# A change to a kernel

A Trainium2 kernel in raw Bass. Each change is traced through the code before it is run; then its result is given, and at the end why.

## The inputs

From the reference program:

~~~python
kernel_name = 'mk_gnn_ffn_d1_gnn_r8_b538a9'
_drawn_inputs = setup_inputs
def setup_inputs(seed: int=0):
    np.random.seed(seed)
    _w = jnp.asarray
    def _rec_inputs():
        import jax
        import jax.numpy as jnp
        _gk = jax.random.key(seed)
        x = -6.415e-05 + 1 * jax.random.normal(jax.random.fold_in(_gk, 1), (2500, 512), jnp.float32)
        src = jax.random.randint(jax.random.fold_in(_gk, 2), (80000,), 0, 2500, jnp.int32)
        dst = jax.random.randint(jax.random.fold_in(_gk, 3), (80000,), 0, 2500, jnp.int32)
        _o = jnp.argsort(dst, stable=True)
        src = src[_o]
        dst = dst[_o]
        return (x, src, dst)
    x, src, dst = _rec_inputs()
    def _L0_gnn_setup():
        import jax, jax.numpy as jnp
        import numpy as np
        N_NODES = 2500
        key = jax.random.key(seed)
        ks = jax.random.split(key, 6)
        d = 512
        E = 80000
        x = jax.random.normal(ks[0], (N_NODES, d), dtype=jnp.float32)
        edge_index = jax.random.randint(ks[1], (2, E), 0, N_NODES, dtype=jnp.int64)
        s = 1.0 / np.sqrt(d)
        W1 = jax.random.uniform(ks[2], (d, d), jnp.float32, -s, s)
        b1 = jax.random.uniform(ks[3], (d,), jnp.float32, -s, s)
        W2 = jax.random.uniform(ks[4], (d, d), jnp.float32, -s, s)
        b2 = jax.random.uniform(ks[5], (d,), jnp.float32, -s, s)
        return {'x': x, 'edge_index': edge_index, 'W1': W1, 'b1': b1, 'W2': W2, 'b2': b2}
    _L0_gnn_all = _L0_gnn_setup()
    _L0_gnn_in = {k: v for k, v in _L0_gnn_all.items() if k in ('W1', 'b1', 'W2', 'b2')}
    del _L0_gnn_all
    def _L0_ffn_setup():
        import jax, jax.numpy as jnp
        import numpy as np
        B, L, D, H, E, K = (8, 1024, 512, 256, 8, 2)
        SCALE = 0.02
        key = jax.random.key(seed)
        ks = jax.random.split(key, 6)
        return {'x': jax.random.normal(ks[0], (B, L, D), dtype=jnp.float32), 'Wg': jax.random.normal(ks[1], (D, E), dtype=jnp.float32) * SCALE, 'W1': jax.random.normal(ks[2], (E, D, H), dtype=jnp.float32) * SCALE, 'b1': jax.random.normal(ks[3], (E, H), dtype=jnp.float32) * SCALE, 'W2': jax.random.normal(ks[4], (E, H, D), dtype=jnp.float32) * SCALE, 'b2': jax.random.normal(ks[5], (E, D), dtype=jnp.float32) * SCALE}
    _L0_ffn_all = _L0_ffn_setup()
    _L0_ffn_in = {k: v for k, v in _L0_ffn_all.items() if k in ('Wg', 'W1', 'b1', 'W2', 'b2')}
    del _L0_ffn_all
    return {'x': x, 'src': src, 'dst': dst, 'L0_gnn_W1': _L0_gnn_in['W1'], 'L0_gnn_b1': _L0_gnn_in['b1'], 'L0_gnn_W2': _L0_gnn_in['W2'], 'L0_gnn_b2': _L0_gnn_in['b2'], 'L0_ffn_Wg': _L0_ffn_in['Wg'], 'L0_ffn_W1': _L0_ffn_in['W1'], 'L0_ffn_b1': _L0_ffn_in['b1'], 'L0_ffn_W2': _L0_ffn_in['W2'], 'L0_ffn_b2': _L0_ffn_in['b2']}
def setup_inputs(seed=0):
    import zlib
    import numpy as np
    out = dict(_drawn_inputs(seed))
    spreads = {}
    factors = {'L0_gnn_b1': 8.0, 'L0_gnn_b2': 3.601, 'L0_ffn_b1': 36.336, 'L0_ffn_b2': 6.562}
    for name, (base, spread) in spreads.items():
        noise = np.random.default_rng([zlib.crc32(name.encode()), seed]).standard_normal(out[name].shape)
        drawn = base * np.exp(spread * noise) if base else spread * noise
        out[name] = jnp.asarray(drawn.astype(out[name].dtype))
    for name, factor in factors.items():
        out[name] = (out[name] * factor).astype(out[name].dtype)
    return out
~~~

## The kernel

This version passes the check below. Parts that the changes do not touch are left out, as marked.

~~~python
from contextlib import ExitStack
import concourse.bass as bass
from concourse import mybir
F32 = mybir.dt.float32
F32R = mybir.dt.float32r
F16 = mybir.dt.float16
BF16 = mybir.dt.bfloat16
I32 = mybir.dt.int32
U32 = mybir.dt.uint32
ALU = mybir.AluOpType
ACT = mybir.ActivationFunctionType
AX = mybir.AxisListType
N, D, E = 2500, 512, 80000
P = 125
T = N // P
KC = D // 128
CH = 128
NCH = E // CH
CPP = NCH // P
W = 20
NW = N // W
MW = W * T
KS = 7
KP = 8
ROWS = 640
G = 5
GN = N // G
WG = NW // G
PARTS = 5
WP = WG // PARTS
TP = T // PARTS
LOOK = 6
RING = 4
NE, H, HC = 8, 256, 2
FAR = -1.0e6
EPS = 1e-5
ROUND = 12582912.0
def gnn_moe(nc, x, src, dst, gW1, gb1, gW2, gb2, Wg, eW1, eb1, eW2, eb2, out):
    ctx = ExitStack()
    with ctx:
        def sem(name):
            return ctx.enter_context(nc.semaphore(name))
        def allocator(stack):
            return lambda name, shape, dt: stack.enter_context(nc.sbuf_tensor(name, shape, dt))
        edge_rows = nc.dram_tensor("edge_rows", [ROWS, 2 * CH], F32).ap()
        spans_d = nc.dram_tensor("spans_d", [2, NCH], F32).ap()
        x2_d = nc.dram_tensor("x2_d", [N, D], F32).ap()
        xt_d = nc.dram_tensor("xt_d", [N, D], F32).ap()
        keep = allocator(ctx)
        eps_t = keep("eps_t", [128, 1], F32)
        ident = keep("ident", [128, 128], F32)
        iota_e = keep("iota_e", [P, NE], F32)
        graph = ExitStack()
        sb = allocator(graph)
        xn_hi = sb("xn_hi", [P, T, D], F16)
        xn_lo = sb("xn_lo", [P, T, D], F16)
        counts = sb("counts", [128, 2, T, GN], BF16)
        gather = ExitStack()
        slot_rows = allocator(gather)("slot_rows", [NW, KS, 2 * CH], F32)
        gather.close()
        hot_key = sb("hot_key", [128, RING, KS, MW], F16)
        hot_lo = sb("hot_lo", [128, RING, 128, KP], F16)
        W1_hi, W1_lo, W2_hi, W2_lo = (sb(n, [128, KC, D], F32R) for n in ("W1_hi", "W1_lo", "W2_hi", "W2_lo"))
        b1_col = sb("b1_col", [128, KC], F32)
        b2_row = sb("b2_row", [P, D], F32)
        key_w = sb("key_w", [128, KS, NW], F32)
        lo_w = sb("lo_w", [128, NW, KP], F16)
        iota_key = sb("iota_key", [128, MW], F16)
        iota_lo = sb("iota_lo", [128, 128, KP], F16)
        win_base = sb("win_base", [128, NW], F32)
        self_row = sb("self_row", [128, 255], F16)
        self_cols = sb("self_cols", [128, MW], F16)
        early = ExitStack()
        sb = allocator(early)
        x_in = sb("x_in", [P, 4, D], F32)
        xn = sb("xn", [P, 2, D], F32)
# ... lines 77 to 79 left out
        rstd1 = sb("rstd1", [P, T], F32)
        W_raw = sb("W_raw", [128, KC, D], F32)
        dst_i = sb("dst_i", [P, CPP * CH], I32)
        src_i = sb("src_i", [P, CPP * CH], I32)
        edge_a = sb("edge_a", [P, CPP, CH], F32)
        edge_rows_sb = sb("edge_rows_sb", [P, CPP, 2, CH], F32)
        pad_rows = sb("pad_rows", [ROWS - NCH, 2 * CH], F32)
        spans = sb("spans", [P, 2, CPP], F32)
        spans_b = sb("spans_b", [NW, 2, NCH], F32)
        hit = sb("hit", [NW, 2, NCH], F32)
        chunk_up = sb("chunk_up", [NW, NCH], F32)
        chunk_down = sb("chunk_down", [NW, NCH], F32)
        win_lo = sb("win_lo", [NW, 1], F32)
        win_hi = sb("win_hi", [NW, 1], F32)
        first = sb("first", [NW, 2], F32)
        slot_iota = sb("slot_iota", [NW, KS], F32)
        slot_i = sb("slot_i", [NW, KS], I32)
        early.close()
        late = ExitStack()
        sb = allocator(late)
        hT_hi = sb("hT_hi", [128, KC, GN], F32R)
        hT_lo = sb("hT_lo", [128, KC, GN], F32R)
        h1 = sb("h1", [128, 2, GN], F32)
        h1_hi = sb("h1_hi", [128, KC, GN], F32R)
        h1_lo = sb("h1_lo", [128, KC, GN], F32R)
        x_res = sb("x_res", [P, 2, D], F32)
        x2 = sb("x2", [P, 2, D], F32)
        xt = sb("xt", [P, 2, D], F32)
# ... lines 108 to 110 left out
        rstd2 = sb("rstd2", [P, 2], F32)
        late.close()
        graph.close()
        ffn = ExitStack()
        sb = allocator(ffn)
# ... lines 116 to 132 left out
        scoreT = sb("scoreT", [NE, 4, P], F32)
        he = sb("he", [128, HC, GN], F32)
        he_hi = sb("he_hi", [128, HC, GN], F32R)
        he_lo = sb("he_lo", [128, HC, GN], F32R)
        acc = sb("acc", [P, 4, D], F32)
        ffn.close()
        psum = ctx.enter_context(nc.psum_tensor("psum", [128, 8, 512], F32))
        WIN, AGG, SM = 0, 2, 6
        names = ("dst_in src_in x_in_a x_in_b x_in_c x_in_d w1_in w2_in small_in tables spans_out spans_in rows_out gathered "
                 "stats_ready std_ready xn_ready xn_hi_ready xn_lo_ready x_used "
                 "w_split w_raw_used idx_ready rows_turned rows_used hot_ready win_done counts_ready agg_done "
                 "hT_hi_ready hT_ready mlp1_done relu_ready h1_split mlp2_done x2_ready std2_ready xt_ready "
                 "res_in_a res_in_b res_sum x2_out_a x2_out_b dve_step act_step pool_step "
                 "ew_in_a ew_in_b ew_split xt_in_a xt_in_b turned xT_hi_ready xT_ready gated exp_ready score_ready scoreT_done scoreT_ready "
                 "base_done base_added gate_done spans_ready keys_ready up_done gelu_ready he_split down_done summed x2_in out_done out_done_b").split()
        S = {n: sem(n) for n in names}
        block = ctx.enter_context(nc.Block())
        x_tiles = x.rearrange("(p t) d -> p t d", t=T)
        x_in_sems = [S["x_in_a"], S["x_in_b"], S["x_in_c"], S["x_in_d"]]
        res_in = [S["res_in_a"], S["res_in_b"]]
        x2_out = [S["x2_out_a"], S["x2_out_b"]]
        ew_in = [S["ew_in_a"], S["ew_in_b"]]
        xt_ins = [S["xt_in_a"], S["xt_in_b"]]
        def stepper(eng, s):
            count = [0]
            def step(ins):
                ins.then_inc(s, 1)
                count[0] += 1
                eng.wait_ge(s, count[0])
            return step
        def mlp1_chunks(part):
            return {0: (0, 1), 1: (2, 3)}.get(part, ())
        def mlp2_tiles(part):
            return {3: (0, 1), 4: (2, 3)}.get(part, ())
        @block.sync
        def _(sp):
            sp.dma_start(dst_i[:], dst.rearrange("(p e) -> p e", p=P)).then_inc(S["dst_in"], 16)
            sp.dma_start(src_i[:], src.rearrange("(p e) -> p e", p=P)).then_inc(S["src_in"], 16)
            for t in range(T):
                if t == 4:
                    sp.wait_ge(S["spans_ready"], 1)
                    sp.dma_start(spans_d.rearrange("a (p c) -> p a c", p=P), spans[:]).then_inc(S["spans_out"], 16)
                    sp.wait_ge(S["tables"], 1)
                    sp.dma_start(edge_rows[NCH:ROWS, :], pad_rows[:]).then_inc(S["rows_out"], 16)
                    sp.wait_ge(S["keys_ready"], 1)
                    sp.dma_start(edge_rows[0:NCH, :].rearrange("(p c) e -> p (c e)", p=P),
                                 edge_rows_sb[:].rearrange("p c a e -> p (c a e)")).then_inc(S["rows_out"], 16)
                    sp.wait_ge(S["spans_out"], 16)
                    sp.dma_start(spans_b[:], spans_d.rearrange("(o a) c -> o a c", o=1).broadcast_to([NW, 2, NCH])).then_inc(S["spans_in"], 16)
                if t >= 4:
                    sp.wait_ge(S["xn_ready"], t - 3)
                sp.dma_start(x_in[:, t % 4], x_tiles[:, t]).then_inc(x_in_sems[t % 4], 16)
            for g in range(G):
                for q in range(4):
                    n = 4 * g + q
                    rows = slice(n * P, (n + 1) * P)
                    sp.wait_ge(S["xt_ready"], n + 1)
                    sp.dma_start(x2_d[rows, :], x2[:, q % 2]).then_inc(x2_out[q % 2], 16)
                    sp.dma_start(xt_d[rows, :], xt[:, q % 2]).then_inc(x2_out[q % 2], 16)
            for b in range(2):
                sp.wait_ge(x2_out[b], 32 * 2 * G)
            sp.dma_start(Wg_raw[:], Wg.rearrange("(k p) e -> p k e", p=128)).then_inc(S["small_in"], 16)
            for e in range(2 * NE):
                if e >= 2:
                    sp.wait_ge(S["ew_split"], e - 1)
                v = (eW1[e // 2].rearrange("(k p) h -> p k h", p=128) if e % 2 == 0
                     else eW2[e // 2].rearrange("(k p) h -> p k h", p=128))
                sp.dma_start(e_raw[:, e % 2].rearrange("p (k h) -> p k h", k=v.shape[1]), v).then_inc(ew_in[e % 2], 16)
            for n in range(T):
                g, q = divmod(n, 4)
                if n >= 2:
                    sp.wait_ge(S["turned"], n - 1)
                sp.dma_start(xt_in[:, n % 2], xt_d[n * P:(n + 1) * P, :]).then_inc(xt_ins[n % 2], 16)
                if q == 3:
                    if g >= 1:
                        sp.wait_ge(S["summed"], 4 * NE * g)
                        sp.dma_start(out.rearrange("(g q p) d -> g p q d", g=G, q=4)[g - 1], acc[:]).then_inc(S["out_done"], 16)
                        sp.wait_ge(S["out_done"], 16 * g)
                    sp.dma_start(acc[:], x2_d.rearrange("(g q p) d -> g p q d", g=G, q=4)[g]).then_inc(S["x2_in"], 16)
            sp.wait_ge(S["summed"], 4 * NE * G)
            sp.dma_start(out.rearrange("(g q p) d -> g p q d", g=G, q=4)[G - 1], acc[:]).then_inc(S["out_done"], 16)
            sp.wait_ge(S["out_done"], 16 * G)
        @block.gpsimd
        def _(pool):
            step = stepper(pool, S["pool_step"])
            small = dict(allow_small_or_imprecise_dtypes=True)
            pool.iota(chunk_up[:], pattern=[[1, NCH]], base=1, channel_multiplier=0, **small)
            pool.iota(chunk_down[:], pattern=[[-1, NCH]], base=NCH, channel_multiplier=0, **small)
            pool.iota(win_lo[:], pattern=[[0, 1]], base=0, channel_multiplier=W, **small)
            pool.iota(win_hi[:], pattern=[[0, 1]], base=W - 1, channel_multiplier=W, **small)
            pool.iota(slot_iota[:], pattern=[[1, KS]], base=0, channel_multiplier=0, **small)
            pool.memset(pad_rows[:, 0:CH], FAR)
            pool.memset(pad_rows[:, CH:2 * CH], -1.0).then_inc(S["tables"], 1)
            pool.memset(ident[:], 0.0)
            pool.memset(eps_t[:], EPS)
            pool.iota(iota_e[:], pattern=[[1, NE]], base=0, channel_multiplier=0, **small)
            pool.memset(lo_w[:], -1.0)
            pool.memset(self_row[:], 0.0)
            step(pool.memset(self_cols[:], 0.0))
            pool.affine_select(out=ident[:], in_=ident[:], compare_op=ALU.not_equal, fill=1.0, base=0,
                               pattern=[[-1, 128]], channel_multiplier=1)
            pool.affine_select(out=self_row[:], in_=self_row[:], compare_op=ALU.not_equal, fill=1.0, base=127,
                               pattern=[[-1, 255]], channel_multiplier=1000)
            cols = self_cols[:].rearrange("p (w h) -> p w h", w=W)
            pool.affine_select(out=cols, in_=cols, compare_op=ALU.not_equal, fill=1.0, base=0,
                               pattern=[[1, W], [-1, T]], channel_multiplier=0)
            pool.iota(iota_key[:], pattern=[[1, MW]], base=0, channel_multiplier=0, **small)
            pool.iota(iota_lo[:], pattern=[[1, 128], [0, KP]], base=0, channel_multiplier=0, **small)
            pool.iota(win_base[:], pattern=[[MW, NW]], base=0, channel_multiplier=0, **small).then_inc(S["tables"], 1)
            def low_parts(a, b):
                for t in range(a, b):
                    pool.wait_ge(S["xn_hi_ready"], t + 1)
                    pool.tensor_tensor(xn_lo[:, t], xn[:, t % 2], xn_hi[:, t], ALU.subtract).then_inc(S["xn_lo_ready"], 1)
            low_parts(0, LOOK)
            pool.wait_ge(S["idx_ready"], 1)
            pool.wait_ge(S["rows_out"], 32)
            for k in range(KS):
                pool.indirect_dma_start(out=slot_rows[:, k], out_offset=None, in_=edge_rows[:, :],
                                        in_offset=bass.IndirectOffsetOnAxis(ap=slot_i[:, k:k + 1], axis=0),
                                        bounds_check=ROWS - 1).then_inc(S["gathered"], 16)
            low_parts(LOOK, T)
            for n, (hi, lo, s) in enumerate(((W1_hi, W1_lo, S["w1_in"]), (W2_hi, W2_lo, S["w2_in"]))):
                pool.wait_ge(s, 16)
                step(pool.tensor_copy(hi[:], W_raw[:]))
                pool.tensor_tensor(lo[:], W_raw[:], hi[:].bitcast(F32), ALU.subtract).then_inc(S["w_split"], 1)
            for g in range(G):
                for m in range(KC):
                    pool.wait_ge(S["relu_ready"], 4 * g + m + 1)
                    if m == 0 and g >= 1:
                        pool.wait_ge(S["mlp2_done"], 4 * g)
                    step(pool.tensor_copy(h1_hi[:, m], h1[:, m % 2]))
                    pool.tensor_tensor(h1_lo[:, m], h1[:, m % 2], h1_hi[:, m].bitcast(F32), ALU.subtract)\
                        .then_inc(S["h1_split"], 1)
                for q in range(4):
                    pool.wait_ge(res_in[q % 2], 16 * (2 * g + q // 2 + 1))
                    pool.tensor_tensor(x_res[:, q % 2], x_res[:, q % 2], b2_row[:], ALU.add).then_inc(S["res_sum"], 1)
            for e in range(2 * NE):
                hi, lo = ((eW1_hi, eW1_lo) if e % 2 == 0 else (eW2_hi, eW2_lo))
                pool.wait_ge(ew_in[e % 2], 16 * (e // 2 + 1))
                hv, lv = (v[:, e // 2].rearrange("p k h -> p (k h)") for v in (hi, lo))
                step(pool.tensor_copy(hv, e_raw[:, e % 2]))
                pool.tensor_tensor(lv, e_raw[:, e % 2], hv.bitcast(F32), ALU.subtract).then_inc(S["ew_split"], 1)
        @block.scalar
        def _(act):
            step = stepper(act, S["act_step"])
            for n, (raw, s) in enumerate(((gW1, S["w1_in"]), (gW2, S["w2_in"]))):
# ... lines 279 to 281 left out
                if n == 0:
                    act.dma_start(b1_col[:], gb1.rearrange("(k p) -> p k", p=128), allow_slow_non_contiguous=True).then_inc(S["small_in"], 16)
                    act.dma_start(b2_row[:], gb2.rearrange("(o n) -> o n", o=1).broadcast_to([P, D])).then_inc(S["small_in"], 16)
                    act.wait_ge(S["tables"], 2)
                    for t in range(T):
                        act.wait_ge(S["stats_ready"], t + 1)
                        act.activation(std1[:, t:t + 1], mv1[:, t, 1:2], ACT.Sqrt, bias=eps_t[0:P, 0:1]).then_inc(S["std_ready"], 1)
                        if t >= 1:
                            act.wait_ge(S["xn_ready"], t)
                            act.activation(xn_hi[:, t - 1], xn[:, (t - 1) % 2], ACT.Copy).then_inc(S["xn_hi_ready"], 1)
                    act.wait_ge(S["xn_ready"], T)
                    act.activation(xn_hi[:, T - 1], xn[:, (T - 1) % 2], ACT.Copy).then_inc(S["xn_hi_ready"], 1)
            def load_residual(g, q):
                n = 4 * g + q
                if n >= 2:
                    act.wait_ge(S["x2_ready"], n - 1)
                act.dma_start(x_res[:, q % 2], x[n * P:(n + 1) * P, :]).then_inc(res_in[q % 2], 16)
            def std2s(g, tiles):
                for q in tiles:
                    act.wait_ge(S["x2_ready"], 4 * g + q + 1)
                    act.activation(std2[:, q % 2:q % 2 + 1], mv2[:, q % 2, 1:2], ACT.Sqrt, bias=eps_t[0:P, 0:1])\
                       .then_inc(S["std2_ready"], 1)
                    if q < 2:
                        load_residual(g, q + 2)
            for it in range(G + 3):
                g = it - 2
                for part in range(PARTS):
                    if 0 <= g < G and part == 0:
                        if g == 0:
                            act.wait_ge(S["w_split"], 2)
                        act.wait_ge(S["agg_done"], g + 1)
                        for c in range(KC):
                            if c == 0 and g >= 1:
                                act.wait_ge(S["mlp1_done"], 4 * g)
                            act.activation(hT_hi[:, c], psum[:, AGG + c, 0:GN], ACT.Copy).then_inc(S["hT_hi_ready"], 1)
                    if part == 0 and 0 <= g - 1 < G:
                        std2s(g - 1, (2, 3))
                    if part == 4 and 0 <= g < G:
                        std2s(g, (0, 1))
                    for j in range(WP):
                        if it < G:
                            w = WG * it + WP * part + j
                            act.wait_ge(S["win_done"], w + 1)
                            if part == 0 and j == 0 and it >= 2:
                                act.wait_ge(S["agg_done"], it - 1)
                            place = W * (WP * part + j)
                            act.activation(counts[:, it % 2, :, place:place + W],
                                           psum[:, WIN + j % 2, 0:MW].rearrange("p (w h) -> p h w", w=W),
                                           ACT.Copy).then_inc(S["counts_ready"], 1)
                    if 0 <= g < G:
                        for m in mlp1_chunks(part):
# ... lines 333 to 340 left out
            for g in range(G):
# ... lines 342 to 352 left out
                if g == 0:
                    act.dma_start(eb1_col[:], eb1.rearrange("e (k p) -> p e k", p=128), allow_slow_non_contiguous=True).then_inc(S["small_in"], 16)
                    act.dma_start(eb2_sb[:], eb2[:, :]).then_inc(S["small_in"], 16)
                    act.wait_ge(S["small_in"], 80)
# ... lines 357 to 368 left out
        def _(dve):
# ... lines 370 to 374 left out
            dve.tensor_reduce(spans[:, 0], dst_v, AX.X, ALU.min)
            dve.tensor_reduce(spans[:, 1], dst_v, AX.X, ALU.max).then_inc(S["spans_ready"], 1)
            dve.wait_ge(S["src_in"], 16)
            step(dve.tensor_scalar(lo_part, src_v, 1.0 / T, 0.5 / T - 0.5, ALU.mult, ALU.add))
            step(dve.tensor_scalar(lo_part, lo_part, ROUND, ROUND, ALU.add, ALU.subtract))
            step(dve.scalar_tensor_tensor(edge_a[:], lo_part, -float(T), src_v, ALU.mult, ALU.add))
            dve.scalar_tensor_tensor(key_part, dst_v, float(T), edge_a[:], ALU.mult, ALU.add).then_inc(S["keys_ready"], 1)
            def normalise(t):
                dve.wait_ge(x_in_sems[t % 4], 16 * (t // 4 + 1))
                step(dve.bn_stats(stat1[:, t], x_in[:, t % 4]))
                dve.bn_aggr(mv1[:, t], stat1[:, t]).then_inc(S["stats_ready"], 1)
            def normalise_end(t):
                dve.wait_ge(S["std_ready"], t + 1)
                step(dve.reciprocal(rstd1[:, t:t + 1], std1[:, t:t + 1]))
                if t >= 2:
                    dve.wait_ge(S["xn_lo_ready"], t - 1)
                ins = dve.tensor_scalar(xn[:, t % 2], x_in[:, t % 4], mv1[:, t, 0:1], rstd1[:, t:t + 1],
                                        ALU.subtract, ALU.mult)
                ins.then_inc(S["xn_ready"], 1)
            def find_windows():
                dve.wait_ge(S["tables"], 1)
                dve.wait_ge(S["spans_in"], 16)
                step(dve.tensor_scalar(hit[:, 0], spans_b[:, 0], win_hi[:], None, ALU.is_le))
                step(dve.scalar_tensor_tensor(hit[:, 0], spans_b[:, 1], win_lo[:], hit[:, 0], ALU.is_ge, ALU.mult))
                step(dve.tensor_tensor(hit[:, 1], hit[:, 0], chunk_down[:], ALU.mult))
                step(dve.tensor_reduce(first[:, 0:1], hit[:, 1], AX.X, ALU.max))
                step(dve.tensor_scalar(first[:, 1:2], first[:, 0:1], -1.0, float(NCH), ALU.mult, ALU.add))
                dve.tensor_scalar(slot_i[:], slot_iota[:], first[:, 1:2], None, ALU.add).then_inc(S["idx_ready"], 1)
            def take_rows(k):
                at = 256 * (k % 2)
                dve.tensor_tensor(key_w[:, k], psum[:, AGG + k // 2, at:at + NW], win_base[:], ALU.subtract)
                dve.tensor_copy(lo_w[:, :, k], psum[:, AGG + k // 2, at + 128:at + 128 + NW]).then_inc(S["rows_used"], 1)
            for t in range(T):
                normalise(t)
                if t >= 1:
                    normalise_end(t - 1)
                if t == LOOK:
                    find_windows()
            normalise_end(T - 1)
            dve.wait_ge(S["tables"], 2)
            dve.wait_ge(S["rows_turned"], KS)
            for k in range(KS):
                take_rows(k)
            dve.wait_ge(S["rows_used"], KS)
            def one_hots(w):
                if w >= RING:
                    dve.wait_ge(S["win_done"], w - RING + 1)
                for k in range(KS):
                    dve.tensor_scalar(hot_key[:, w % RING, k], iota_key[:], key_w[:, k, w:w + 1], None, ALU.is_equal)
                dve.tensor_tensor(hot_lo[:, w % RING], iota_lo[:],
                                  lo_w[:, w].rearrange("p (o k) -> p o k", o=1).broadcast_to([128, 128, KP]),
                                  ALU.is_equal).then_inc(S["hot_ready"], 1)
            def split_sums(g):
                if g == 0:
                    dve.wait_ge(S["w_split"], 2)
                for c in range(KC):
                    dve.wait_ge(S["hT_hi_ready"], 4 * g + c + 1)
                    dve.tensor_tensor(hT_lo[:, c], psum[:, AGG + c, 0:GN], hT_hi[:, c].bitcast(F32), ALU.subtract)\
                       .then_inc(S["hT_ready"], 1)
            def residual(g, q):
                n = 4 * g + q
                dve.wait_ge(S["mlp2_done"], n + 1)
                dve.wait_ge(S["res_sum"], n + 1)
                if n >= 2:
                    dve.wait_ge(x2_out[q % 2], 32 * (2 * g + q // 2))
                step(dve.tensor_tensor(x2[:, q % 2], psum[0:P, SM + q % 2, :], x_res[:, q % 2], ALU.add))
                step(dve.bn_stats(stat2[:, q % 2], x2[:, q % 2]))
                dve.bn_aggr(mv2[:, q % 2], stat2[:, q % 2]).then_inc(S["x2_ready"], 1)
            def residual_end(g, q):
                n = 4 * g + q
                dve.wait_ge(S["std2_ready"], n + 1)
                step(dve.reciprocal(rstd2[:, q % 2:q % 2 + 1], std2[:, q % 2:q % 2 + 1]))
                dve.tensor_scalar(xt[:, q % 2], x2[:, q % 2], mv2[:, q % 2, 0:1], rstd2[:, q % 2:q % 2 + 1],
                                  ALU.subtract, ALU.mult).then_inc(S["xt_ready"], 1)
            for it in range(G + 3):
                g = it - 2
# ... lines 451 to 468 left out
            for g in range(G):
                for q in range(4):
                    n = 4 * g + q
                    dve.wait_ge(S["xT_hi_ready"], n + 1)
                    dve.tensor_tensor(xT_lo[:, :, q * P:(q + 1) * P], psum[:, n % 2, 0:4 * P].rearrange("p (c n) -> p c n", c=KC),
                                      xT_hi[:, :, q * P:(q + 1) * P].bitcast(F32), ALU.subtract).then_inc(S["xT_ready"], 1)
                if g == 0:
                    dve.wait_ge(S["small_in"], 48)
                    step(dve.tensor_copy(Wg_hi[:], Wg_raw[:]))
                    dve.tensor_tensor(Wg_lo[:], Wg_raw[:], Wg_hi[:].bitcast(F32), ALU.subtract).then_inc(S["w_split"], 1)
                dve.wait_ge(S["gate_done"], g + 1)
                lg = psum[0:P, 2, 0:4 * NE].rearrange("p (q e) -> p q e", q=4)
# ... lines 481 to 508 left out
                for q in range(4):
                    dve.wait_ge(S["base_done"], 4 * g + q + 1)
                    dve.tensor_tensor(acc[:, q], psum[0:P, 5 + q % 2, :], acc[:, q], ALU.add).then_inc(S["base_added"], 1)
                dve.wait_ge(S["base_added"], 4 * (g + 1))
                for e in range(NE):
                    for m in range(HC):
# ... lines 515 to 518 left out
                        step(dve.tensor_copy(he_hi[:, m], he[:, m]))
                        dve.tensor_tensor(he_lo[:, m], he[:, m], he_hi[:, m].bitcast(F32), ALU.subtract).then_inc(S["he_split"], 1)
                    for q in range(4):
                        n = 4 * (g * NE + e) + q
                        dve.wait_ge(S["down_done"], n + 1)
                        if e:
                            dve.wait_ge(S["summed"], n - 3)
                        dve.scalar_tensor_tensor(acc[:, q], psum[0:P, 5 + q % 2, :], score[:, q, e:e + 1], acc[:, q],
                                                 ALU.mult, ALU.add).then_inc(S["summed"], 1)
        @block.tensor
        def _(pe):
            mm = pe.matmul
            pe.wait_ge(S["tables"], 2)
            pe.wait_ge(S["gathered"], 16 * KS)
            for k in range(KS):
                at = 256 * (k % 2)
                pe.transpose(psum[:, AGG + k // 2, at:at + NW], slot_rows[:, k, 0:CH], ident[0:NW, 0:NW])
                pe.transpose(psum[:, AGG + k // 2, at + 128:at + 128 + NW], slot_rows[:, k, CH:2 * CH], ident[0:NW, 0:NW])\
                  .then_inc(S["rows_turned"], 1)
            def window(w, j):
                free = {0: w, 1: w - 1}.get(j, w - 1)
                if free > 0:
                    pe.wait_ge(S["counts_ready"], free)
                pe.wait_ge(S["hot_ready"], w + 1)
                bank = psum[:, WIN + j % 2, 0:MW]
                mm(bank, self_row[:, 127 - w:255 - w], self_cols[:], start=True, stop=False)
                for k in range(KS):
                    ins = mm(bank, hot_lo[:, w % RING, :, k], hot_key[:, w % RING, k], start=False, stop=(k == KS - 1))
                ins.then_inc(S["win_done"], 1)
            def sums(g, part):
                if part == 0:
                    pe.wait_ge(S["counts_ready"], WG * (g + 1))
                    if g >= 1:
                        pe.wait_ge(S["hT_ready"], 4 * g)
                for t in range(TP * part, TP * part + TP):
                    if g == 0:
                        pe.wait_ge(S["xn_hi_ready"], t + 1)
                        pe.wait_ge(S["xn_lo_ready"], t + 1)
                    for n, half in enumerate((xn_hi, xn_lo)):
                        for c in range(KC):
                            ins = mm(psum[:, AGG + c, 0:GN], half[:, t, c * 128:(c + 1) * 128], counts[0:P, g % 2, t],
                                     start=(t == 0 and n == 0), stop=(t == T - 1 and n == 1))
                if part == PARTS - 1:
                    ins.then_inc(S["agg_done"], 1)
            def mlp1(g, m):
                if m == 0:
                    pe.wait_ge(S["hT_ready"], 4 * (g + 1))
                    pe.wait_ge(S["w_split"], 1)
                if m >= 2:
                    pe.wait_ge(S["relu_ready"], 4 * g + m - 1)
                elif g >= 1:
                    pe.wait_ge(S["x2_ready"], 4 * g + m - 1)
                cols = slice(m * 128, (m + 1) * 128)
                trio = [(W1_hi, hT_hi), (W1_lo, hT_hi), (W1_hi, hT_lo)]
                for k in range(KC):
                    for n, (w_, h_) in enumerate(trio):
                        ins = mm(psum[:, SM + m % 2, 0:GN], w_[:, k, cols], h_[:, k], start=(k == 0 and n == 0),
                                 stop=(k == KC - 1 and n == 2))
                ins.then_inc(S["mlp1_done"], 1)
            def mlp2(g, q):
                if q == 0:
                    pe.wait_ge(S["h1_split"], 4 * (g + 1))
# ... lines 581 to 603 left out
            for g in range(G):
# ... lines 605 to 630 left out
                for q in range(4):
# ... lines 632 to 634 left out
                    elif g >= 1:
                        pe.wait_ge(S["summed"], 4 * NE * g)
                    mm(psum[0:P, 5 + q % 2, :], scoreT[:, q], eb2_sb[:], start=True, stop=True).then_inc(S["base_done"], 1)
                for e in range(NE):
                    pe.wait_ge(S["ew_split"], 2 * NE if g else 2 * e + 2)
# ... lines 640 to 664 left out
_INS = ["x", "src", "dst", "L0_gnn_W1", "L0_gnn_b1", "L0_gnn_W2", "L0_gnn_b2",
        "L0_ffn_Wg", "L0_ffn_W1", "L0_ffn_b1", "L0_ffn_W2", "L0_ffn_b2"]
def kernel(**inputs):
# ... lines 668 to 672 left out
    for name in _INS:
        a = _np.ascontiguousarray(inputs[name])
        arrays[f"in_{name}"] = a
        args.append(nc.dram_tensor(f"in_{name}", a.shape, mybir.dt.from_np(a.dtype), kind="ExternalInput").ap())
    args.append(nc.dram_tensor("out_x", (N, D), F32, kind="ExternalOutput").ap())
# ... lines 678 to 681 left out
~~~

## The check

Each version is built for the chip and then run in the instruction-level simulator with its race detector on. The run must end, and the outputs must be finite and agree with the reference within bounds. A version can fail by a data race, a semaphore race, a deadlock, NaN or inf, wrong values, a read of memory that it has not written, or a refusal by the build. The simulator fills memory that was never written with NaN and refuses most reads of bytes that still belong to an earlier tile.

## Change 1, to the kernel above

~~~diff
--- before.py
+++ after.py
@@ -21,6 +21,7 @@
 NW = N // W
 MW = W * T
 KS = 7
+FULL = 255
 KP = 8
 ROWS = 640
 G = 5
@@ -46,17 +47,31 @@
         spans_d = nc.dram_tensor("spans_d", [2, NCH], F32).ap()
         x2_d = nc.dram_tensor("x2_d", [N, D], F32).ap()
         xt_d = nc.dram_tensor("xt_d", [N, D], F32).ap()
+        range_d = nc.dram_tensor("range_d", [1, 2 * NW + 1], I32).ap()
+        counts_d = nc.dram_tensor("counts_d", [2, 128, T, N], BF16).ap()
         keep = allocator(ctx)
         eps_t = keep("eps_t", [128, 1], F32)
         ident = keep("ident", [128, 128], F32)
+        ones = keep("ones", [P, 1], F32)
+        flag_i = keep("flag_i", [1, 1], I32)
+        range_row = keep("range_row", [1, 2 * NW + 1], I32)
         iota_e = keep("iota_e", [P, NE], F32)
         graph = ExitStack()
         sb = allocator(graph)
         xn_hi = sb("xn_hi", [P, T, D], F16)
         xn_lo = sb("xn_lo", [P, T, D], F16)
+        general = ExitStack()
+        gb = allocator(general)
+        key_all = gb("key_all", [128, ROWS], F32)
+        lo_all = gb("lo_all", [128, ROWS], F32)
+        gen_key = gb("gen_key", [128, MW], F16)
+        gen_lo = gb("gen_lo", [128, 128], F16)
+        gen_counts = gb("gen_counts", [128, 2, T, W], BF16)
+        general.close()
         counts = sb("counts", [128, 2, T, GN], BF16)
         gather = ExitStack()
         slot_rows = allocator(gather)("slot_rows", [NW, KS, 2 * CH], F32)
+        dst_next = allocator(gather)("dst_next", [P, 2, CPP * CH], I32)
         gather.close()
         hot_key = sb("hot_key", [128, RING, KS, MW], F16)
         hot_lo = sb("hot_lo", [128, RING, 128, KP], F16)
@@ -92,6 +107,8 @@
         win_lo = sb("win_lo", [NW, 1], F32)
         win_hi = sb("win_hi", [NW, 1], F32)
         first = sb("first", [NW, 2], F32)
+        span_i = sb("span_i", [NW, 2], I32)
+        flaw = sb("flaw", [P, 4], F32)
         slot_iota = sb("slot_iota", [NW, KS], F32)
         slot_i = sb("slot_i", [NW, KS], I32)
         early.close()
@@ -144,6 +161,8 @@
                  "hT_hi_ready hT_ready mlp1_done relu_ready h1_split mlp2_done x2_ready std2_ready xt_ready "
                  "res_in_a res_in_b res_sum x2_out_a x2_out_b dve_step act_step pool_step "
                  "ew_in_a ew_in_b ew_split xt_in_a xt_in_b turned xT_hi_ready xT_ready gated exp_ready score_ready scoreT_done scoreT_ready "
+                 "next_blank next_in flaws_ready flaws_done range_ready range_out range_in gen_turned gen_taken gen_free gen_ready gen_win gen_evac gen_saved "
+                 "gen_half counts_final counts_in agg_main rest_in "
                  "base_done base_added gate_done spans_ready keys_ready up_done gelu_ready he_split down_done summed x2_in out_done out_done_b").split()
         S = {n: sem(n) for n in names}
         block = ctx.enter_context(nc.Block())
@@ -168,6 +187,13 @@
         def _(sp):
             sp.dma_start(dst_i[:], dst.rearrange("(p e) -> p e", p=P)).then_inc(S["dst_in"], 16)
             sp.dma_start(src_i[:], src.rearrange("(p e) -> p e", p=P)).then_inc(S["src_in"], 16)
+            sp.wait_ge(S["next_blank"], 1)
+            row = CPP * CH
+            for n, ahead in enumerate((1, FULL)):
+                sp.dma_start(dst_next[0:P - 1, n], dst[ahead:ahead + (P - 1) * row].rearrange("(p e) -> p e", e=row))\
+                  .then_inc(S["next_in"], 16)
+                sp.dma_start(dst_next[P - 1:P, n, 0:row - ahead], dst[ahead + (P - 1) * row:E].rearrange("(o e) -> o e", o=1))\
+                  .then_inc(S["next_in"], 16)
             for t in range(T):
                 if t == 4:
                     sp.wait_ge(S["spans_ready"], 1)
@@ -182,13 +208,42 @@
                 if t >= 4:
                     sp.wait_ge(S["xn_ready"], t - 3)
                 sp.dma_start(x_in[:, t % 4], x_tiles[:, t]).then_inc(x_in_sems[t % 4], 16)
-            for g in range(G):
-                for q in range(4):
+            sp.wait_ge(S["range_ready"], 2)
+            sp.dma_start(range_d[0, 0:2 * NW].rearrange("(w a) -> w a", a=2), span_i[:]).then_inc(S["range_out"], 16)
+            sp.dma_start(range_d[:, 2 * NW:], flag_i[:]).then_inc(S["range_out"], 16)
+            sp.wait_ge(S["range_out"], 32)
+            sp.dma_start(range_row[:], range_d[:, :]).then_inc(S["range_in"], 16)
+            sp.wait_ge(S["range_in"], 16)
+            flag = sp.value_load(range_row[0:1, 2 * NW:], min_val=0, max_val=1)
+            with sp.If(flag > 0):
+                with sp.Fori(0, NW) as w:
+                    sp.wait_ge(S["gen_evac"], w + 1)
+                    for n in range(2):
+                        sp.dma_start(counts_d[n, :, :, bass.ds(w * W, W)], gen_counts[:, n]).then_inc(S["gen_saved"], 16)
+            def store(g, tiles):
+                for q in tiles:
                     n = 4 * g + q
                     rows = slice(n * P, (n + 1) * P)
                     sp.wait_ge(S["xt_ready"], n + 1)
                     sp.dma_start(x2_d[rows, :], x2[:, q % 2]).then_inc(x2_out[q % 2], 16)
                     sp.dma_start(xt_d[rows, :], xt[:, q % 2]).then_inc(x2_out[q % 2], 16)
+            def group_counts(n, g):
+                return counts[:, g % 2], counts_d[n, :, :, g * GN:(g + 1) * GN]
+            for it in range(G + 3):
+                if 0 <= it - 3:
+                    store(it - 3, (2, 3))
+                if 0 <= it - 2 < G:
+                    store(it - 2, (0, 1))
+                if 0 <= it - 1 < G:
+                    with sp.If(flag > 0):
+                        sp.wait_ge(S["agg_main"], it)
+                        sp.dma_start(*group_counts(1, it - 1)).then_inc(S["rest_in"], 16)
+                if it < G:
+                    sp.wait_ge(S["counts_ready"], WG * (it + 1))
+                    with sp.If(flag > 0):
+                        sp.dma_start(*group_counts(0, it)).then_inc(S["counts_in"], 16)
+                        sp.wait_ge(S["counts_in"], 16 * (it + 1))
+                    sp.sem_inc(S["counts_final"], 1)
             for b in range(2):
                 sp.wait_ge(x2_out[b], 32 * 2 * G)
             sp.dma_start(Wg_raw[:], Wg.rearrange("(k p) e -> p k e", p=128)).then_inc(S["small_in"], 16)
@@ -216,6 +271,9 @@
         def _(pool):
             step = stepper(pool, S["pool_step"])
             small = dict(allow_small_or_imprecise_dtypes=True)
+            pool.memset(dst_next[:, 0], N)
+            pool.memset(dst_next[:, 1], -1).then_inc(S["next_blank"], 1)
+            pool.memset(ones[:], 1.0)
             pool.iota(chunk_up[:], pattern=[[1, NCH]], base=1, channel_multiplier=0, **small)
             pool.iota(chunk_down[:], pattern=[[-1, NCH]], base=NCH, channel_multiplier=0, **small)
             pool.iota(win_lo[:], pattern=[[0, 1]], base=0, channel_multiplier=W, **small)
@@ -400,6 +458,17 @@
                 step(dve.tensor_reduce(first[:, 0:1], hit[:, 1], AX.X, ALU.max))
                 step(dve.tensor_scalar(first[:, 1:2], first[:, 0:1], -1.0, float(NCH), ALU.mult, ALU.add))
                 dve.tensor_scalar(slot_i[:], slot_iota[:], first[:, 1:2], None, ALU.add).then_inc(S["idx_ready"], 1)
+                step(dve.tensor_tensor(hit[:, 1], hit[:, 0], chunk_up[:], ALU.mult))
+                step(dve.tensor_reduce(first[:, 0:1], hit[:, 1], AX.X, ALU.max))
+                step(dve.tensor_copy(span_i[:, 0:1], first[:, 1:2]))
+                step(dve.scalar_tensor_tensor(span_i[:, 1:2], first[:, 1:2], 1.0, first[:, 0:1], ALU.add, ALU.max))
+                step(dve.scalar_tensor_tensor(flaw[:, 0:1], first[:, 1:2], float(KS), first[:, 0:1], ALU.add, ALU.is_lt))
+                dve.wait_ge(S["next_in"], 64)
+                for n, op in enumerate((ALU.is_gt, ALU.is_equal)):
+                    step(dve.tensor_tensor(edge_a[:].rearrange("p c e -> p (c e)"), dst_i[:], dst_next[:, n], op))
+                    step(dve.tensor_reduce(flaw[:, n + 1:n + 2], edge_a[:], AX.XY, ALU.max))
+                step(dve.tensor_reduce(flaw[:, 3:4], flaw[:, 0:3], AX.X, ALU.add))
+                dve.tensor_copy(flaw[:, 0:1], flaw[:, 3:4]).then_inc(S["flaws_ready"], 1)
             def take_rows(k):
                 at = 256 * (k % 2)
                 dve.tensor_tensor(key_w[:, k], psum[:, AGG + k // 2, at:at + NW], win_base[:], ALU.subtract)
@@ -416,6 +485,38 @@
             for k in range(KS):
                 take_rows(k)
             dve.wait_ge(S["rows_used"], KS)
+            dve.wait_ge(S["flaws_done"], 1)
+            dve.tensor_scalar(flag_i[:], psum[0:1, SM, 0:1], 1.0, None, ALU.min).then_inc(S["range_ready"], 2)
+            dve.wait_ge(S["range_in"], 16)
+            flag = dve.value_load(range_row[0:1, 2 * NW:], min_val=0, max_val=1)
+            with dve.If(flag > 0):
+                dve.memset(key_all[:], FAR)
+                step(dve.memset(lo_all[:], -1.0))
+                dve.wait_ge(S["gen_turned"], 1)
+                for n, (table, j) in enumerate((table, j) for table in (key_all, lo_all) for j in range(CPP)):
+                    place = table[:, 0:NCH].rearrange("p (c j) -> p j c", j=CPP)[:, j]
+                    dve.tensor_copy(place, psum[:, AGG + n // 4, 128 * (n % 4):128 * (n % 4) + P]).then_inc(S["gen_taken"], 1)
+                dve.wait_ge(S["gen_taken"], 2 * CPP)
+                visit = dve.alloc_register("dve_visit")
+                dve.reg_mov(visit, 0)
+                with dve.Fori(0, NW) as w:
+                    start = dve.value_load(range_row[0:1, bass.ds(w * 2, 1)], min_val=0, max_val=NCH)
+                    end = dve.value_load(range_row[0:1, bass.ds(w * 2 + 1, 1)], min_val=1, max_val=NCH + 1)
+                    with dve.Fori(start, end) as c:
+                        n = dve.snap(visit, min_val=0, max_val=NW * NCH)
+                        dve.wait_ge(S["gen_free"], n + 1)
+                        dve.tensor_scalar(gen_key[:], iota_key[:], win_base[:, bass.ds(w, 1)], key_all[:, bass.ds(c, 1)],
+                                          ALU.add, ALU.is_equal)
+                        dve.tensor_scalar(gen_lo[:], iota_lo[:, :, 0], lo_all[:, bass.ds(c, 1)], None, ALU.is_equal)\
+                           .then_inc(S["gen_ready"], 1)
+                        dve.reg_add(visit, visit, 1)
+                    dve.wait_ge(S["gen_win"], w + 1)
+                    dve.wait_ge(S["gen_saved"], w * 32)
+                    total = psum[:, WIN, 0:MW].rearrange("p (w h) -> p h w", w=W)
+                    dve.tensor_copy(gen_counts[:, 0], total).then_inc(S["gen_half"], 1)
+                    dve.wait_ge(S["gen_half"], w + 1)
+                    dve.tensor_tensor(gen_counts[:, 1], total, gen_counts[:, 0], ALU.subtract).then_inc(S["gen_evac"], 1)
+                dve.wait_ge(S["gen_saved"], 32 * NW)
             def one_hots(w):
                 if w >= RING:
                     dve.wait_ge(S["win_done"], w - RING + 1)
@@ -535,6 +636,31 @@
                 pe.transpose(psum[:, AGG + k // 2, at:at + NW], slot_rows[:, k, 0:CH], ident[0:NW, 0:NW])
                 pe.transpose(psum[:, AGG + k // 2, at + 128:at + 128 + NW], slot_rows[:, k, CH:2 * CH], ident[0:NW, 0:NW])\
                   .then_inc(S["rows_turned"], 1)
+            pe.wait_ge(S["flaws_ready"], 1)
+            mm(psum[0:1, SM, 0:1], flaw[:, 0:1], ones[:], start=True, stop=True).then_inc(S["flaws_done"], 1)
+            pe.wait_ge(S["range_in"], 16)
+            flag = pe.value_load(range_row[0:1, 2 * NW:], min_val=0, max_val=1)
+            with pe.If(flag > 0):
+                pe.wait_ge(S["rows_used"], KS)
+                for n, (v, j) in enumerate((v, j) for v in range(2) for j in range(CPP)):
+                    ins = pe.transpose(psum[:, AGG + n // 4, 128 * (n % 4):128 * (n % 4) + P], edge_rows_sb[:, j, v], ident[0:P, 0:P])
+                ins.then_inc(S["gen_turned"], 1)
+                pe.sem_inc(S["gen_free"], 1)
+                visit = pe.alloc_register("pe_visit")
+                pe.reg_mov(visit, 0)
+                bank = psum[:, WIN, 0:MW]
+                with pe.Fori(0, NW) as w:
+                    start = pe.value_load(range_row[0:1, bass.ds(w * 2, 1)], min_val=0, max_val=NCH)
+                    end = pe.value_load(range_row[0:1, bass.ds(w * 2 + 1, 1)], min_val=1, max_val=NCH + 1)
+                    pe.wait_ge(S["gen_evac"], w)
+                    mm(bank, self_row[:, bass.ds(w * -1 + 127, 128)], self_cols[:], start=True, stop=False)
+                    with pe.Fori(start, end) as c:
+                        n = pe.snap(visit, min_val=0, max_val=NW * NCH)
+                        pe.wait_ge(S["gen_ready"], n + 1)
+                        mm(bank, gen_lo[:], gen_key[:], start=False, stop=False).then_inc(S["gen_free"], 1)
+                        pe.reg_add(visit, visit, 1)
+                    mm(psum[0:127, WIN, 0:MW], self_row[:, 128:255], self_cols[:], start=False, stop=True)\
+                      .then_inc(S["gen_win"], 1)
             def window(w, j):
                 free = {0: w, 1: w - 1}.get(j, w - 1)
                 if free > 0:
@@ -547,7 +673,7 @@
                 ins.then_inc(S["win_done"], 1)
             def sums(g, part):
                 if part == 0:
-                    pe.wait_ge(S["counts_ready"], WG * (g + 1))
+                    pe.wait_ge(S["counts_final"], g + 1)
                     if g >= 1:
                         pe.wait_ge(S["hT_ready"], 4 * g)
                 for t in range(TP * part, TP * part + TP):
@@ -559,7 +685,16 @@
                             ins = mm(psum[:, AGG + c, 0:GN], half[:, t, c * 128:(c + 1) * 128], counts[0:P, g % 2, t],
                                      start=(t == 0 and n == 0), stop=(t == T - 1 and n == 1))
                 if part == PARTS - 1:
-                    ins.then_inc(S["agg_done"], 1)
+                    ins.then_inc(S["agg_main"], 1)
+                    with pe.If(flag > 0):
+                        pe.wait_ge(S["rest_in"], 16 * (g + 1))
+                        for t in range(T):
+                            for half in (xn_hi, xn_lo):
+                                for c in range(KC):
+                                    mm(psum[:, AGG + c, 0:GN], half[:, t, c * 128:(c + 1) * 128], counts[0:P, g % 2, t],
+                                       start=False, stop=(t == T - 1 and half is xn_lo), skip_group_check=True)
+                    mm(psum[0:127, AGG + KC - 1, 0:MW], self_row[:, 128:255], self_cols[:], start=False, stop=True,
+                       skip_group_check=True).then_inc(S["agg_done"], 1)
             def mlp1(g, m):
                 if m == 0:
                     pe.wait_ge(S["hT_ready"], 4 * (g + 1))
~~~

### Trace

1. Diff in order.
- Constant `FULL` = 255. DRAM `range_d` [1,251] and `counts_d`.
- Kept SBUF: `ones`, `flag_i`, `range_row`.
- Group `general` (`key_all`, `lo_all`, `gen_key`, `gen_lo`, `gen_counts`) closes before `counts`. `dst_next` joins `gather`. `span_i` and `flaw` join `early`.
- New semaphores, `next_blank` to `rest_in`.
- SP: four loads of `dst_next`, the range round trip, a flag branch, and a regrouped store loop with `counts_final`.
- Pool: memsets of `dst_next` and `ones`.
- DVE: flaw computation, `flag_i`, and a conditional general path containing one `step(...)`.
- PE: flaw matmul into bank 6, a conditional general path, `sums` waiting on `counts_final`, and a zero matmul into bank 5.

2. Space. Known `graph` tensors: `xn_hi` and `xn_lo` 40960, `counts` 40000, `hot_key` 22400, `hot_lo` 8192, weights 32768, `b1_col` and `b2_row` 2064, `key_w` 3500, `lo_w` 2000, `iota_key` 800, `iota_lo` 2048, `win_base` 500, `self_row` 510, `self_cols` 800. That gives 156542. The printed `early` tensors add 49520 and the kept ones 1560, so 207622. The omitted statistics lines are small (sizes not printed). The Trainium skill's SBUF page gives about 208 KiB usable, 212992 bytes. The margin is about 5 KiB, and growth is about 1036 bytes. It fits.

3. Overlaps. The `general` total is 2560+2560+800+256+1600 = 7776 bytes, under the 40000 of `counts`. `dst_next` occupies offsets 7168 to 12288 of the region where `hot_key` (22400) starts. Does `hot_key` overwrite it early? Its readers are DVE ops inside `find_windows`, each closed by `step`, and DVE itself writes `hot_key` later. That order holds.

4. `dst_next` contents. Pool fills half 0 with 2500 and half 1 with -1, and `next_blank` lets SP load. With row = 640: ahead 1 loads 124 full rows, then 639 elements on partition 124; ahead 255 loads 124 rows, then 385 elements. The source end is 80000 in both. Four loads give `next_in` 64, which DVE waits for in full, so sharing the semaphore is harmless. Nothing is read unwritten.

5. Flaw values. `flaw[:,0]` tests first+7 < last+1, and NW = P = 125 fills every row. The passing kernel uses seven slots; a window holds about 640 edges and would need at least 770 to touch eight chunks. `flaw[:,1]` tests dst > next. The inputs are sorted by `argsort(dst)`, and the final blank 2500 exceeds every dst, so it is 0. `flaw[:,2]` tests dst equal to the one 255 ahead, needing a node with 256 edges when the mean is 32, so it is 0. The sum is 0, the copy goes into `flaw[:,0]`, then `flaws_ready`.

6. Is `chunk_up` written? Yes, by the first iota before `tables` 1, for which `find_windows` waits. Reusing `edge_a` as scratch follows its reader, the keys op, on the same engine, with many completed `step` waits between.

7. Matmul of `flaw` and `ones`: K = 125, output [1,1] in bank 6. `ones` is set on Pool before `tables` 2. DVE reads the bank after `flaws_done`. PE next uses bank 6 in `mlp1(0,0)`, behind `hT_ready`, which DVE raises later. No bank conflict. `flag_i` = min(0,1) = 0.

8. `then_inc(S["range_ready"], 2)` meets the wait for 2 in one go. The Trainium skill's overview says compute semaphores go by 1. The printed code does not show whether the builder refuses 2, so a small risk of refusal remains.

9. Range round trip: 32 on `range_out`, then 16 on `range_in`, for which SP, DVE and PE each wait before `value_load`. Each gets flag 0, and all three skip their branches.

10. SP loop. it=0 waits `counts_ready` 25 and raises `counts_final` 1; it=1 waits 50; it=2 first stores tiles 0 and 1 of group 0 on `xt_ready` 1 and 2, whose square roots ACT issues in part 4 of it=2. it=7 stores tiles 2 and 3 of group 4. All 20 tiles are stored. The skipped branch owes no count to `counts_final`, whose `sem_inc` sits outside it.

11. The zero matmul in `sums`: columns 128 to 254 of `self_row` hold no one, since the single one is at partition 0, column 127. It adds zero on bits already set, and `agg_done` is still raised once per group.

12. Python-side state across a branch. `stepper` does `ins.then_inc(s, 1)`, `count[0] += 1`, `eng.wait_ge(s, count[0])`. The count advances while the kernel is being built, whichever way the branch goes at run time. Inside `with dve.If(flag > 0):` stands `step(dve.memset(lo_all[:], -1.0))`. Does the skipped path still balance? Let the count before it be c, with `dve_step` at c. Building the block takes the Python count to c+1. At run time flag is 0, so memset, increment and wait are skipped and the semaphore stays c.

13. The next DVE `step` in the printed lines is in `residual(0,0)`: `step(dve.tensor_tensor(x2[:, 0], ...))`. Its increment takes `dve_step` to c+1, but the count is now c+2, and so is the wait. No printed line outside the branch repays the missing unit: `If` has no else, and no other engine increments `dve_step`. The DVE binding of `step` is among the omitted lines 370 to 374, but the printed stepper is the only factory and `dve_step` is in the names. DVE therefore stops after that add.

14. Consequences. `x2_ready` never reaches 1, so ACT stops in `std2s(0, (0, 1))`, `xt_ready` stays 0, SP stops in `store(0, (0, 1))`, and PE later lacks `x2_ready` for `mlp1(1, 0)`. Before this, `one_hots` and `split_sums` contain no `step`, so the run gets that far.

15. Weighing. The stall holds on every schedule whenever flag is 0, which these inputs give. It would vanish only with flag 1. The increment by 2 is only a possible refusal by the build. The forecast is a hang in the first residual tile.

Verdict before the run: it deadlocks (chance of passing: 4 in 100).

### Result

The version deadlocked.

~~~text
DeadlockException: Deadlock detected!
simulate(): machine quiescent with 10 timeline(s) still parked — deadlock:
  Core 0: DVE waits for an instruction of its own.
  The program has branches, so an instruction said to be still to come may never run.
  Core 0: DVE is stuck at I-2502 (BNStats, kernel.py:542): dve_step (Sem143) is 59 and must be >= 60. DVE I-2502 (BNStats, kernel.py:542) would add 1, but DVE is stuck at it; 199 more instructions would add to it.
  Core 0: ACT is stuck at I-901 (Activation, kernel.py:360): x2_ready (Sem135) is 0 and must be >= 1. DVE I-2504 (BNStatsAggregate, kernel.py:543) would add 1, but comes 1 instruction after I-2502, where DVE is stuck; 19 more instructions would add to it.
  Core 0: PE is stuck at I-5817 (EventSemaphore, just before kernel.py:670): counts_ready (Sem127) is 70 and must be >= 71. ACT I-909 (Activation, kernel.py:386) would add 1, but comes 4 instructions after I-901, where ACT is stuck; 54 more instructions would add to it.
  Core 0: PL is stuck at I-486 (TensorTensor, kernel.py:326): res_in_a (Sem138) is 16 and must be >= 32. ACT I-903 (DMACopy, kernel.py:356) would add 16, but comes 1 instruction after I-901, where ACT is stuck; 8
~~~

## Trying a fix

Steps 12 and 13 found this fault: `dve_step` is 59 and must be >= 60 at DVE I-2502, since the skipped `step` counted only at build. The `lo_all` memset still needs a completion wait, on a semaphore used only inside the branch; no other printed branch calls `step`.

~~~diff
--- before.py
+++ after.py
@@ -163,5 +163,5 @@
                  "ew_in_a ew_in_b ew_split xt_in_a xt_in_b turned xT_hi_ready xT_ready gated exp_ready score_ready scoreT_done scoreT_ready "
                  "next_blank next_in flaws_ready flaws_done range_ready range_out range_in gen_turned gen_taken gen_free gen_ready gen_win gen_evac gen_saved "
-                 "gen_half counts_final counts_in agg_main rest_in "
+                 "gen_half gen_blank counts_final counts_in agg_main rest_in "
                  "base_done base_added gate_done spans_ready keys_ready up_done gelu_ready he_split down_done summed x2_in out_done out_done_b").split()
         S = {n: sem(n) for n in names}
@@ -492,5 +492,6 @@
             with dve.If(flag > 0):
                 dve.memset(key_all[:], FAR)
-                step(dve.memset(lo_all[:], -1.0))
+                dve.memset(lo_all[:], -1.0).then_inc(S["gen_blank"], 1)
+                dve.wait_ge(S["gen_blank"], 1)
                 dve.wait_ge(S["gen_turned"], 1)
                 for n, (table, j) in enumerate((table, j) for table in (key_all, lo_all) for j in range(CPP)):
~~~

With flag 0 neither the increment nor the wait on `gen_blank` runs, and the build-time count stays equal to `dve_step`. With flag 1 the copies still wait for the memset. One more semaphore should fit. The remaining risk is what the hang hid: the regrouped stores gate `counts_final`, and left-out lines fix where `residual_end` stands. The printed order points to an acyclic chain, so a pass is likely. Chance of passing: 86 in 100.

The patched version passed the check.

The run confirms that the flag-0 path now completes with correct values, so the forecast's worry about the regrouped stores did not materialise. It says nothing of the branch with flag 1, where the new wait would run, and the patched version was not run on a chip. The patch cures the fault: the memset's wait stays where its copies need it. It gives up no overlap and no part of the change.

## Why change 1 failed

The deciding rule comes from the code: a build-time running count, here `count[0]` in `stepper`, holds only if every counted increment executes or the skipped path makes the same increments. Before the change every printed DVE `step` stood outside any runtime branch, so each counted increment ran.

With flag 0 a chip would hang too (not run): the Trainium skill's page "Debugging Trainium Hangs" lists unsatisfiable semaphore waits as a cause.

The trace in hindsight. The forecast was right, and by the real cause. Steps 12 and 13 decided it. Their c is 58: 3 printed DVE steps for the keys, 20 in `normalise`, 20 in `normalise_end` and 15 in `find_windows`.

Step 14 is false in "PE later lacks `x2_ready` for `mlp1(1, 0)`": PE is stuck earlier, at its wait on `counts_ready`, because ACT stopped before it copied out window `w` = 70, the 71st. The space, overlap and flaw numbers in steps 2 to 5 recount correctly.

The doubt in step 8 about `then_inc(S["range_ready"], 2)` is settled for the build and the simulator only; the patched version keeps that line. Step 13 rested partly on the omitted DVE binding of `step`; the 58 printed steps agree with the message.

To carry over. When a runtime branch is added to code whose wait thresholds are counted in Python, check that no helper advancing that count is called inside the branch unless the skipped path makes the same increments or no later wait rests on the count.
